# A change to a kernel

A Trainium2 kernel in raw Bass. Each change is traced through the code before it is run; then its result is given, and at the end why.

## The inputs

From the reference program:

~~~python
kernel_name = 'mk_gnn_preln_d1_gnn_r32_d9c630'
~~~

The reference program's inputs, by name, type and shape:

~~~text
x: float32 [500, 256]
src: int32 [16500]
dst: int32 [16500]
edge_attr_128: float32 [16500, 128]
edge_weight: float32 [16500]
L0_gnn_w1: float32 [256, 64]
L0_gnn_b1: float32 [64]
L0_gnn_kw1: float32 [128, 32]
L0_gnn_kb1: float32 [32]
L0_gnn_kw2: float32 [32, 4160]
L0_gnn_kb2: float32 [4160]
L0_gnn_w2: float32 [64, 256]
L0_gnn_b2: float32 [256]
L0_gnn_g_in: float32 [256]
L0_gnn_be_in: float32 [256]
L0_gnn_m_in: float32 [256]
L0_gnn_v_in: float32 [256]
L0_gnn_g_msg: float32 [64]
L0_gnn_be_msg: float32 [64]
L0_gnn_m_msg: float32 [64]
L0_gnn_v_msg: float32 [64]
L0_gnn_g_upd: float32 [64]
L0_gnn_be_upd: float32 [64]
L0_gnn_m_upd: float32 [64]
L0_gnn_v_upd: float32 [64]
L0_gnn_g_out: float32 [256]
L0_gnn_be_out: float32 [256]
L0_gnn_m_out: float32 [256]
L0_gnn_v_out: float32 [256]
~~~

## The kernel

This version passes the check below. Parts that the changes do not touch are left out, as marked.

~~~python
import concourse.bass as bass
from concourse import mybir
from contextlib import ExitStack
N, D, E, H, KH, DE = 500, 256, 16500, 64, 32, 128
P = 128
TILES = -(-E // P)
QT = 4
HT = QT // 2
GQ = 4
GT = QT * GQ
GROUPS = TILES // GT
assert TILES == GROUPS * GT + 1
FQUADS = GROUPS * GQ
QUADS = FQUADS + 1
PAIRS = 2 * FQUADS + 1
HALVES = 4
# ... lines 17 to 29 stand in the diff
    fp32, bf16, fp16, i32, u32 = (mybir.dt.float32, mybir.dt.bfloat16, mybir.dt.float16, mybir.dt.int32,
                                  mybir.dt.uint32)
    ALU = mybir.AluOpType
    ACT = mybir.ActivationFunctionType
    AX = mybir.AxisListType
    ds = bass.ds
    table = nc.dram_tensor("m_table", (2 * N, P), fp32).ap()
    with ExitStack() as ctx:
        def sb(name, shape, dt=fp32):
            return ctx.enter_context(nc.sbuf_tensor(name, shape, dt))
        def pb(name, shape, dt=fp32):
            return ctx.enter_context(nc.psum_tensor(name, shape, dt))
        def sem(name):
            return ctx.enter_context(nc.semaphore(name))
        xs = sb("xs", [NP, 2, 2, D])
        srcb = sb("srcb", [P, FQUADS * HT * P], fp16)
        srce = sb("srce", [P, TILES], i32)
        dste = sb("dste", [P, TILES], i32)
        tile_i = sb("tile_i", [P, TILES], i32)
        we = sb("we", [P, TILES])
        ea = sb("ea", [P, LEAD + 1, GT * P])
        ea_last = sb("ea_last", [P, P])
        w1s = sb("w1s", [P, 2, H])
        kw1s = sb("kw1s", [P, KH])
        kbd = sb("kbd", [P, CA, P])
        w2s = sb("w2s", [P, D])
# ... lines 56 to 62 stand in the diff
        sd = sb("sd", [P, 4])
        rs = sb("rs", [P, 4])
        nt = sb("nt", [P, 4])
        scl = sb("scl", [P, 4])
        bia = sb("bia", [P, 4])
        varo = sb("varo", [P, D])
        sdo = sb("sdo", [P, D])
        rso = sb("rso", [P, D])
        nto = sb("nto", [P, D])
        w2e = sb("w2e", [P, D])
        xb = sb("xb", [NP, 2, 2, D])
        st = sb("st", [NP, NC, 6])
        mv = sb("mv", [NP, NC, 2])
        lv = sb("lv", [NP, NC])
        lsd = sb("lsd", [NP, NC])
        lrs = sb("lrs", [NP, NC])
        lnt = sb("lnt", [NP, NC])
        lnb = sb("lnb", [NP, NC])
        h = sb("h", [NP, NC, D])
        lit = sb("lit", [P, 2, N])
        mt = sb("mt", [H, N])
        m3 = sb("m3", [NP, NC, 3, H], bf16)
        mrem = sb("mrem", [NP, NC, H])
        mrem2 = sb("mrem2", [NP, NC, H])
        mtab = sb("mtab", [NP, NC, 2, P])
        nid = sb("nid", [P, NC])
        par_i = sb("par_i", [P, TILES], i32)
        tpar_i = sb("tpar_i", [P, TILES], i32)
        par = sb("par", [P, TILES, 2])
        src2 = sb("src2", [P, TILES], i32)
        base = sb("base", [P, TILES])
        half_f = sb("half_f", [1, TILES + 3])
        half_i = sb("half_i", [1, TILES + 3], i32)
        rel = sb("rel", [P, TILES])
        off = sb("off", [P, TILES])
        off2 = sb("off2", [P, TILES])
# ... lines 99 to 129 stand in the diff
        h_ready = sem("h_ready")
        hT_ready = sem("hT_ready")
        li_ready = sem("li_ready")
        z_ready = sem("z_ready")
        mt_ready = sem("mt_ready")
        mT_ready = sem("mT_ready")
        m3_ready = sem("m3_ready")
        mtab_ready = sem("mtab_ready")
        table_sent = sem("table_sent")
        consts_ready = sem("consts_ready")
        bad_ready = sem("bad_ready")
        badsum_ready = sem("badsum_ready")
# ... lines 142 to 147 stand in the diff
        onehot_ready = sem("onehot_ready")
        front_done = sem("front_done")
        sm_ready = sem("sm_ready")
        rhs_ready = sem("rhs_ready")
        back_done = sem("back_done")
        prod_ready = sem("prod_ready")
        added = sem("added")
        sweep_done = sem("sweep_done")
        u_done = sem("u_done")
        updt_ready = sem("updt_ready")
        rows_ready = sem("rows_ready")
        w2e_ready = sem("w2e_ready")
        out_mm = sem("out_mm")
# ... lines 161 to 166 stand in the diff
            missed = eng.value_load(flag[0:1, 0:1], min_val=0, max_val=P)
            with eng.If(missed > 0):
                with eng.Fori(1, SWEEPS + 1) as s:
                    eng.wait_ge(sweep_done, s)
                    sweep(s)
                eng.wait_ge(sweep_done, SWEEPS + 1)
            eng.end_ifs()
# ... lines 174 to 200 stand in the diff
                sp.wait_ge(out_ready, 2 * c + 2)
                sp.dma_start(rows_of[:, c], outs[:, c]).then_inc(out_sent, 16)
# ... lines 203 to 232 stand in the diff
                            out=sg[:, slot, t, :], out_offset=None, in_=table,
                            in_offset=bass.IndirectOffsetOnAxis(ap=gfix[:, slot, t:t + 1].bitcast(u32), axis=0)
                        ).then_inc(gathered[slot], 16)
# ... lines 236 to 254 stand in the diff
                    gather(q)
                group(0, first=True)
                with pool.Fori(1, GROUPS - 1) as g:
                    group(g)
                group(GROUPS - 1, last=True)
# ... lines 260 to 272 stand in the diff
            act.wait_ge(scales_ready, 1)
            for c in range(NC):
                nc.scalar.activation(h[:, c, :], xs[:, c // 2, c % 2, :], ACT.Relu, scale=lrs[:, c:c + 1],
                                     bias=lnb[:, c:c + 1]).then_inc(h_ready, 1)
            act.wait_ge(scales_ready, 2)
            act.wait_ge(hT_ready, 1)
            for a in range(2):
                nc.scalar.activation(lit[:, a, :], pf[:, a, 0:N], ACT.Relu, scale=scl[:, a:a + 1],
                                     bias=bia[:, a:a + 1]).then_inc(li_ready, 1)
            act.wait_ge(z_ready, 1)
            nc.scalar.activation(mt[:], pa[0:H, 0, 0:N], ACT.Relu, scale=scl[0:H, 2:3],
                                 bias=bia[0:H, 2:3]).then_inc(mt_ready, 1)
# ... lines 285 to 294 stand in the diff
                        act.wait_ge(back_done, p0 + 2 * (qi - 1))
                    for t in range(HT):
                        for b in range(2):
                            ins = nc.scalar.activation(sm[:, pq, t, b, :], pf[:, pq, t * H:(t + 1) * H], ACT.Copy,
                                                       scale=par[:, ds(tile + t, 1), b])
                    ins.then_inc(sm_ready, 1)
                def take_products(qi, q, h, tiles=HT, first=False):
                    act.wait_ge(back_done, p0 + 2 * qi + (h + 1))
# ... lines 303 to 321 stand in the diff
            sweeps(act, sweep)
            act.wait_ge(u_done, 1)
            nc.scalar.activation(updt[:], pr[:, 0, 0:N // 2], ACT.Relu, scale=scl[:, 3:4],
                                 bias=bia[:, 3:4]).then_inc(updt_ready, 1)
        @block.vector
        def _(dve):
            done = [0]
            def step(ins):
                done[0] += 1
                ins.then_inc(dv, 1)
                dve.wait_ge(dv, done[0])
            def inverse_root(r, s, v, t):
                step(nc.vector.reciprocal(r, s))
                step(nc.vector.tensor_tensor(t, r, r, ALU.mult))
# ... lines 336 to 341 stand in the diff
            step(ins)
            for c in range(NC):
                ins = nc.vector.bn_aggr(mv[:, c, :], st[:, c, :])
            step(ins)
            step(nc.vector.tensor_scalar_add(lv[:], mv[:, :, 1], LN_EPS))
            dve.wait_ge(ld["cols"], 16)
            nc.vector.tensor_scalar_add(var[:], colp[:, 12:16], BN_EPS).then_inc(stats_ready, 1)
            dve.wait_ge(roots_ready, 1)
            dve.wait_ge(stats_ready, 1)
            inverse_root(lrs[:], lsd[:], lv[:], lnt[:])
            step(nc.vector.tensor_tensor(lnb[:], mv[:, :, 0], lrs[:], ALU.mult))
            nc.vector.tensor_scalar_mul(lnb[:], lnb[:], -1.0).then_inc(scales_ready, 1)
            inverse_root(rs[:], sd[:], var[:], nt[:])
            step(nc.vector.tensor_tensor(scl[:], colp[:, 0:4], rs[:], ALU.mult))
            step(nc.vector.tensor_copy(nt[:], colp[:, 8:12]))
            step(nc.vector.tensor_tensor(nt[:, 2:3], colp[:, 10:11], colp[:, 16:17], ALU.subtract))
            step(nc.vector.tensor_tensor(nt[:], nt[:], scl[:], ALU.mult))
            nc.vector.tensor_tensor(bia[:], colp[:, 4:8], nt[:], ALU.subtract).then_inc(scales_ready, 1)
# ... lines 360 to 370 stand in the diff
            step(nc.vector.tensor_copy(par[:, :, 1], par_i[:]))
            nc.vector.tensor_scalar(par[:, :, 0], par[:, :, 1], -1.0, 1.0, ALU.mult, ALU.add)
            nc.vector.tensor_scalar_mul(src2[:], srce[:], 2.0)
            step(nc.vector.tensor_single_scalar(tpar_i[:], tile_i[:], 1, op=ALU.bitwise_and))
            step(nc.vector.tensor_tensor(base[:], tile_i[:], tpar_i[:], ALU.subtract))
            step(nc.vector.tensor_scalar_mul(half_f[:, 0:TILES], base[0:1, :], 0.5))
            step(nc.vector.tensor_copy(half_i[:], half_f[:]))
            step(nc.vector.tensor_tensor(rel[:], dste[:], base[:], ALU.subtract))
            def slot_weights():
                for a in range(HALVES):
                    for b in range(2):
                        ins = nc.vector.scalar_tensor_tensor(out=wsel[:, :, b, a], in0=rel[:],
                                                             scalar=float(2 * a + b), in1=we[:],
                                                             op0=ALU.is_equal, op1=ALU.mult)
                return ins
            def half_weights():
                return nc.vector.tensor_tensor(wa[:], wsel[:, :, 0, :], wsel[:, :, 1, :], ALU.add)
            step(slot_weights())
            half_weights().then_inc(index_ready, 1)
            step(nc.vector.tensor_scalar_add(off[:], rel[:], -MID))
# ... lines 391 to 406 stand in the diff
            nc.vector.tensor_copy(mtab[:, :, 1, H:P], mp).then_inc(mtab_ready, 1)
            step(nc.vector.tensor_copy(m3[:, :, 0, :], mp))
            step(nc.vector.tensor_tensor(mrem[:], mp, m3[:, :, 0, :], ALU.subtract))
            step(nc.vector.tensor_copy(m3[:, :, 1, :], mrem[:]))
# ... lines 411 to 421 stand in the diff
            dve.wait_ge(cleared, 1)
            def sweep(s):
                f0, q0, p0, a0 = s * FQUADS, s * QUADS, s * PAIRS, s * TILES
                first_sweep = isinstance(s, int)
                def one_hot(qi, slot, chunks=range(NC), first=False):
                    if chunks[0] == 0 and not first:
                        dve.wait_ge(front_done, f0 + (qi - 3))
                    for c in chunks:
                        ins = nc.vector.tensor_scalar(oh[:, slot, c, :], srcb[0:NP, ds(qi * (HT * P), HT * P)],
                                                      nid[0:NP, c:c + 1], None, ALU.is_equal)
                    if chunks[-1] == NC - 1:
                        ins.then_inc(onehot_ready, 1)
                def outer(t0, qi, q, h, tiles=HT, first=False):
                    if h == 0:
                        dve.wait_ge(r_ready, q0 + (qi + 1))
                    if not first:
# ... lines 438 to 444 stand in the diff
                    dve.reg_load(regs[0:tiles], half_i[0:1, ds(t0, tiles)])
                    return [dve.snap(r, min_val=0, max_val=AW - HALVES) for r in regs[0:tiles]]
                def add(place, qi, q, t, first=False):
                    if t % HT == 0:
# ... lines 449 to 456 stand in the diff
                    for q in range(GQ):
                        qi, t0 = g * GQ + q, g * GT + q * QT
                        outers = 2 if not last or q < GQ - 2 else 1 if q == GQ - 2 else 0
                        one_hots = not last or q == 0
                        places = load_places(t0)
                        for t in range(QT):
                            add(places[t], qi, q, t, first and q == 0)
                            if t % HT == 0 and t // HT < outers:
                                outer(t0 + 2 * QT, qi + 2, q + 2, t // HT, HT if outers == 2 else 1)
# ... lines 466 to 472 stand in the diff
                    one_hot(q, q, first=True)
                for q in range(2):
                    for h in range(2):
# ... lines 476 to 482 stand in the diff
                    with dve.Fori(GROUPS - LEAD, GROUPS - 1) as g:
                        group(g)
                else:
                    with dve.Fori(1, GROUPS - 1) as g:
                        group(g)
                group(GROUPS - 1, last=True)
                add(load_places(TILES - 1, 1)[0], FQUADS, GQ, 0)
                dve.wait_ge(added, a0 + TILES)
            sweep(0)
            dve.sem_inc(sweep_done, 1)
            dve.wait_ge(flag_ready, 1)
            missed = dve.value_load(flag[0:1, 0:1], min_val=0, max_val=P)
            with dve.If(missed > 0):
                nc.vector.memset(am[:], 0.0)
                nc.vector.memset(base[:], float(-WIN))
                nc.vector.memset(half_f[:], float(-HALVES)).then_inc(win_step, 1)
                with dve.Fori(1, SWEEPS + 1) as s:
                    dve.wait_ge(sweep_done, s)
                    dve.wait_ge(win_step, s * 4 - 3)
                    nc.vector.tensor_scalar_add(half_f[:], half_f[:], float(HALVES))
                    nc.vector.tensor_scalar_add(base[:], base[:], float(WIN)).then_inc(win_step, 1)
# ... lines 504 to 512 left out
                    dve.sem_inc(sweep_done, 1)
            dve.end_ifs()
            dve.wait_ge(roots_ready, 2)
            inverse_root(rso[:], sdo[:], varo[:], nto[:])
            step(nc.vector.tensor_tensor(rso[:], rso[:], rowp[:, 0, :], ALU.mult))
            dve.wait_ge(ld["w2"], 32)
            nc.vector.tensor_tensor(w2e[:], w2s[:], rso[:], ALU.mult).then_inc(w2e_ready, 1)
            step(nc.vector.tensor_tensor(nto[:], rowp[:, 4, :], rowp[:, 2, :], ALU.subtract))
            step(nc.vector.tensor_tensor(nto[:], nto[:], rso[:], ALU.mult))
            step(nc.vector.tensor_tensor(nto[:], nto[:], rowp[:, 1, :], ALU.add))
            for c in range(NC):
                ins = nc.vector.tensor_tensor(xb[:, c // 2, c % 2, :], xs[:, c // 2, c % 2, :], nto[0:NP, :], ALU.add)
            step(ins)
            for c in range(NC):
                dve.wait_ge(out_mm, c + 1)
                nc.vector.tensor_tensor(outs[:, c // 2, c % 2, :], xb[:, c // 2, c % 2, :],
# ... lines 529 to 545 stand in the diff
                for a in range(2):
# ... lines 547 to 560 stand in the diff
                                          ident[0:H, 0:H])
            ins.then_inc(mT_ready, 1)
# ... lines 563 to 572 stand in the diff
                f0, q0, p0 = s * FQUADS, s * QUADS, s * PAIRS
                first_sweep = isinstance(s, int)
                def front(qi, slot, first=False):
                    pe.wait_ge(onehot_ready, f0 + (qi + 1))
                    if not first:
                        pe.wait_ge(sm_ready, f0 + (qi - 1))
                    pq = slot % 2
                    for t in range(HT):
                        for c in range(NC):
                            for part in range(3):
                                ins = nc.tensor.matmul(pf[:, pq, t * H:(t + 1) * H],
                                                       oh[:, slot, c, t * P:(t + 1) * P], m3[:, c, part, :],
                                                       start=c == 0 and part == 0, stop=c == NC - 1 and part == 2)
# ... lines 586 to 611 stand in the diff
                        if not (last and q == GQ - 1):
# ... lines 613 to 619 stand in the diff
                if first_sweep:
                    with pe.Fori(1, GROUPS - LEAD) as g:
                        group(g, edge=True)
                    with pe.Fori(GROUPS - LEAD, GROUPS - 1) as g:
                        group(g)
                else:
                    with pe.Fori(1, GROUPS - 1) as g:
                        group(g)
                group(GROUPS - 1, last=True)
# ... lines 629 to 638 stand in the diff
            pe.wait_ge(w2e_ready, 1)
            for c in range(2):
                for b in range(2):
                    nc.tensor.matmul(pa[0:NP, 2 * c + b, 0:D], updt[b * H:(b + 1) * H, c * NP:(c + 1) * NP],
                                     w2e[b * H:(b + 1) * H, :], start=True, stop=True).then_inc(out_mm, 1)
def kernel(x, src, dst, edge_attr_128, edge_weight, **params):
    import numpy as np
    import concourse.bacc as bacc
    from concourse import mybir as mb
    from concourse.bass_utils import run_bass_kernel_spmd
    p = {k[len("L0_gnn_"):]: np.asarray(v) for k, v in params.items()}
    src, dst, w = np.asarray(src), np.asarray(dst), np.asarray(edge_weight)
    pad = TILES * P - E
    src = np.concatenate([src, np.zeros(pad, src.dtype)])
    dst = np.concatenate([dst, np.repeat(dst[-1:], pad)])
    w = np.concatenate([w, np.zeros(pad, w.dtype)])
    kern = np.concatenate([p["kw2"], p["kb2"][None]]).reshape(C1, H + 1, H)
    wide = lambda v: np.concatenate([v, np.zeros(P - H, v.dtype)])
    twice = lambda v: np.concatenate([v, v])
    cols = [c for k in ("g", "be", "m", "v") for c in
            (p[k + "_in"][:P], p[k + "_in"][P:], wide(p[k + "_msg"]), twice(p[k + "_upd"]))] + [wide(p["b1"])]
    rows = [p[k + "_out"] for k in ("g", "be", "m", "v")] + [p["b2"], p["kb1"]]
    arrays = {
        "x": np.asarray(x),
        "src_row": src[:FQUADS * QT * P].reshape(FQUADS, 2, HT * P)[:, 1].reshape(1, -1),
        "src_col": src.reshape(TILES, P).T,
        "dst": dst.reshape(TILES, P).T,
        "tile_dst": dst[None, ::P],
        "w": w.reshape(TILES, P).T,
        "ea_t": np.concatenate([np.asarray(edge_attr_128), np.zeros((pad, DE), np.float32)]).T,
        "w1": p["w1"], "kw1": p["kw1"],
        "kmat": kern[:, 1:, :].transpose(2, 0, 1), "kmat0": kern[:, 0, :], "w2": p["w2"],
        "cols": np.stack(cols, axis=1), "rows": np.concatenate(rows)[None, :],
        "const": np.concatenate([np.eye(P), np.arange(P)[:, None]], axis=1).astype(np.float32),
# ... lines 673 to 676 left out
    args.append(nc.dram_tensor("out_x", (N, D), mb.dt.float32, kind="ExternalOutput").ap())
# ... lines 678 to 680 left out
~~~

## The check

Each version is built for the chip and then run in the instruction-level simulator with its race detector on. The run must end, and the outputs must be finite and agree with the reference within bounds. A version can fail by a data race, a semaphore race, a deadlock, NaN or inf, wrong values, a read of memory that it has not written, or a refusal by the build. The simulator fills memory that was never written with NaN and refuses most reads of bytes that still belong to an earlier tile.

## Change 1, to the kernel above

~~~diff
--- before.py
+++ after.py
@@ -17,13 +17,17 @@
 WIN = 2 * HALVES
 C1 = KH + 1
 RW = HALVES * C1
-TW = RW + 2 * HALVES
-CA = C1 + 2
+TW = RW + WIN
+ODD_B, MAIN, EVEN_B = 0, 2, C1 + 2
+CA = EVEN_B + 2
 AW = N // 2 + HALVES - 1
 NC, NP = 4, N // 4
 SWEEPS = -(-N // WIN)
-EARLY = 2
-LEAD = 3
+LEAD = 4
+BEFORE = LEAD + 1
+EDGE_STEPS = BEFORE + FQUADS - LEAD * GQ
+SRC_PARTS = (3 * GQ, 10, 10)
+assert sum(SRC_PARTS) == FQUADS
 BN_EPS = LN_EPS = 1e-5
 MID = (WIN - 1) / 2
 def gnn_kernel(nc, x, src_row, src_col, dst, tile_dst, w, ea_t, w1, kw1, kmat, kmat0, w2, cols, rows, const, out):
@@ -56,7 +60,6 @@
         colp = sb("colp", [P, 17])
         rowp = sb("rowp", [P, 5, D])
         kb1b = sb("kb1b", [P, KH])
-        kb1n = sb("kb1n", [P, KH])
         cst = sb("cst", [P, P + 1])
         ident, pcol = cst[:, 0:P], cst[:, P:P + 1]
         var = sb("var", [P, 4])
@@ -99,31 +102,34 @@
         worst = sb("worst", [P, 1])
         bad = sb("bad", [P, 1])
         ones = sb("ones", [P, 1])
+        root_of_one = sb("root_of_one", [P, 1])
         flag = sb("flag", [1, 1], i32)
         wsel = sb("wsel", [P, TILES, 2, HALVES])
         wa = sb("wa", [P, TILES, HALVES])
-        rsb = sb("rsb", [P, TILES, KH])
-        rq = sb("rq", [P, GQ, QT, C1])
+        rsb = sb("rsb", [P, TILES, C1])
+        rq = sb("rq", [P, GQ, QT, H])
         oh = sb("oh", [NP, GQ, NC, HT * P], bf16)
         sg = sb("sg", [P, GQ, HT, P])
         sm = sb("sm", [P, 2, HT, 2, H])
         gfix = sb("gfix", [P, GQ, HT], i32)
         rhs = sb("rhs", [P, 2, QT, C1, HALVES])
-        prod = sb("prod", [P, GQ, HT, TW])
+        prod = sb("prod", [P, GQ, HT * TW])
         am = sb("am", [P, CA, AW])
-        updt = sb("updt", [P, N // 2])
-        outs = sb("outs", [NP, 2, 2, D])
+        updt = lit[:, 0, 0:N // 2]
+        outs = h[:].rearrange("p (c b) d -> p c b d", b=2)
         pf = pb("pf", [P, 2, 512])
         pr = pb("pr", [P, 2, 512])
         pa = pb("pa", [P, 4, 512])
-        ld = {k: sem("ld_" + k) for k in ("x", "src0", "src1", "srce", "dst", "tile", "w", "w1", "kw1", "k", "w2",
+        ld = {k: sem("ld_" + k) for k in ("x", "src0", "src1", "src2", "srce", "dst", "tile", "w", "w1", "kw1", "k", "w2",
                                           "cols", "rows", "kb1", "cst", "ea_last")}
-        ea_pre = [sem(f"ea_pre{i}") for i in range(LEAD)]
+        ea_first = [sem(f"ea_first{i}") for i in range(GQ)]
+        ea_pre = [sem(f"ea_pre{i}") for i in range(1, LEAD)]
         ea_in = [sem(f"ea_in{i}") for i in range(GQ)]
         gathered = [sem(f"gathered{i}") for i in range(GQ)]
         dv = sem("dv")
         win_step = sem("win_step")
         cleared = sem("cleared")
+        ones_ready = sem("ones_ready")
         stats_ready = sem("stats_ready")
         roots_ready = sem("roots_ready")
         scales_ready = sem("scales_ready")
@@ -142,6 +148,7 @@
         flag_ready = sem("flag_ready")
         index_ready = sem("index_ready")
         index_fixed = sem("index_fixed")
+        last_gather = sem("last_gather")
         edge_done = sem("edge_done")
         edge_taken = sem("edge_taken")
         r_ready = sem("r_ready")
@@ -161,6 +168,10 @@
         out_ready = sem("out_ready")
         out_sent = sem("out_sent")
         block = ctx.enter_context(nc.Block())
+        def steps_taken(qi, edge):
+            if not edge:
+                return EDGE_STEPS
+            return max(BEFORE + qi - 2, BEFORE) if isinstance(qi, int) else qi + (BEFORE - 2)
         def sweeps(eng, sweep):
             sweep(0)
             eng.wait_ge(flag_ready, 1)
@@ -174,27 +185,32 @@
         @block.sync
         def _(sp):
             sp.dma_start(xs[:], x.rearrange("(c p b) d -> p c b d", p=NP, b=2)).then_inc(ld["x"], 16)
+            sp.dma_start(kw1s[:], kw1).then_inc(ld["kw1"], 16)
             sp.dma_start(colp[:], cols).then_inc(ld["cols"], 16)
-            sp.dma_start(cst[:], const).then_inc(ld["cst"], 16)
-            sp.dma_start(kw1s[:], kw1).then_inc(ld["kw1"], 16)
+            for q in range(GQ):
+                sp.dma_start(ea[:, 0, q * QT * P:(q + 1) * QT * P],
+                             ea_t[:, q * QT * P:(q + 1) * QT * P]).then_inc(ea_first[q], 16)
             sp.dma_start(w1s[:], w1.rearrange("(a p) k -> p a k", p=P)).then_inc(ld["w1"], 16)
-            for g in range(LEAD):
-                sp.dma_start(ea[:, g, :], ea_t[:, g * GT * P:(g + 1) * GT * P]).then_inc(ea_pre[g], 16)
             sp.dma_start(ea_last[:], ea_t[:, (TILES - 1) * P:]).then_inc(ld["ea_last"], 16)
+            for g in range(1, LEAD):
+                sp.dma_start(ea[:, g, :], ea_t[:, g * GT * P:(g + 1) * GT * P]).then_inc(ea_pre[g - 1], 16)
             def load_quad(g, q):
                 col = g * (GT * P) + q * (QT * P)
                 sp.dma_start(ea[:, LEAD, q * QT * P:(q + 1) * QT * P],
                              ea_t[:, ds(col, QT * P)]).then_inc(ea_in[q], 16)
+            sp.wait_ge(table_sent, 16)
             for q in range(GQ):
                 load_quad(LEAD, q)
             sp.wait_ge(cleared, 2)
             for b in range(2):
-                sp.dma_start(kbd[b * H:(b + 1) * H, 0:C1, b * H:(b + 1) * H], kmat).then_inc(ld["k"], 16)
-                sp.dma_start(kbd[0:C1, C1 + b, b * H:(b + 1) * H], kmat0).then_inc(ld["k"], 16)
+                to = slice(b * H, (b + 1) * H)
+                sp.dma_start(kbd[to, MAIN:MAIN + C1, to], kmat).then_inc(ld["k"], 16)
+                sp.dma_start(kbd[0:C1, EVEN_B + b, to], kmat0).then_inc(ld["k"], 16)
+                sp.dma_start(kbd[H:H + C1, ODD_B + b, to], kmat0).then_inc(ld["k"], 16)
                 sp.dma_start(w2s[b * H:(b + 1) * H, :], w2).then_inc(ld["w2"], 16)
             with sp.Fori(LEAD, GROUPS - 1) as g:
                 for q in range(GQ):
-                    sp.wait_ge(edge_done, g * GQ + (q + 2))
+                    sp.wait_ge(edge_done, g * GQ + (q + (BEFORE - LEAD * GQ + 1)))
                     load_quad(g + 1, q)
             rows_of = out.rearrange("(c p b) d -> p c b d", p=NP, b=2)
             for c in range(2):
@@ -203,30 +219,24 @@
             sp.wait_ge(out_sent, 32)
         @block.gpsimd
         def _(pool):
-            half = LEAD * GQ * HT * P
-            pool.dma_start(srcb[:, 0:half], src_row[:, 0:half].to_broadcast([P, half])).then_inc(ld["src0"], 16)
-            pool.dma_start(srcb[:, half:],
-                           src_row[:, half:].to_broadcast([P, FQUADS * HT * P - half])).then_inc(ld["src1"], 16)
+            def load_src(part):
+                cols = slice(sum(SRC_PARTS[:part]) * HT * P, sum(SRC_PARTS[:part + 1]) * HT * P)
+                pool.dma_start(srcb[:, cols], src_row[:, cols].to_broadcast([P, SRC_PARTS[part] * HT * P])
+                               ).then_inc(ld[f"src{part}"], 16)
+            load_src(0)
             nc.gpsimd.memset(am[:], 0.0).then_inc(cleared, 1)
             nc.gpsimd.memset(kbd[:], 0.0).then_inc(cleared, 1)
             pool.wait_ge(consts_ready, 1)
             def sweep(s):
                 q0, p0 = s * QUADS, s * PAIRS
                 first_sweep = isinstance(s, int)
-                def fix_indices(t0, qi, slot, tiles=HT, first=False):
-                    if not first:
-                        pool.wait_ge(back_done, p0 + 2 * (qi - 3) - 1)
+                def fix_indices(t0, slot, tiles=HT):
                     nc.gpsimd.tensor_tensor(gfix[:, slot, 0:tiles], src2[:, ds(t0, tiles)], par_i[:, ds(t0, tiles)],
                                             ALU.add).then_inc(index_fixed, 1)
-                def make_r(t0, qi, slot, fixed, tiles=QT, first=False):
-                    if first_sweep:
-                        pool.wait_ge(edge_taken, QUADS if tiles == 1 else qi + 2)
+                def wait_to_gather(qi, first=False):
+                    pool.wait_ge(index_fixed, q0 + (qi + 1))
                     if not first:
-                        pool.wait_ge(back_done, p0 + 2 * (qi - 3))
-                    pool.wait_ge(index_fixed, q0 + fixed)
-                    nc.gpsimd.tensor_tensor(rq[:, slot, 0:tiles, 0:KH], rsb[:, ds(t0, tiles), :],
-                                            kb1b[:].unsqueeze(1).to_broadcast([P, tiles, KH]),
-                                            ALU.add).then_inc(r_ready, 1)
+                        pool.wait_ge(back_done, p0 + 2 * (qi - 4) + 1)
                 def gather(slot, tiles=HT):
                     for t in range(tiles):
                         pool.indirect_dma_start(
@@ -236,19 +246,20 @@
                 def group(g, first=False, last=False):
                     for q in range(GQ):
                         qi, t0 = g * GQ + q, g * GT + q * QT
-                        slot, tiles = (q + 3) % GQ, HT
-                        if last and q > 0:
-                            tiles = 1 if q == 1 else 0
-                        if tiles:
-                            fix_indices(t0 + 3 * QT, qi + 3, slot, tiles, first and q == 0)
-                        if not (last and q == GQ - 1):
-                            make_r(t0 + 2 * QT, qi + 2, (q + 2) % GQ, qi + 4 if tiles else QUADS,
-                                   1 if last and q == GQ - 2 else QT, first and q < 2)
-                        gather(slot, tiles)
-                for q in range(GQ - 1):
-                    fix_indices(q * QT, q, q, first=True)
-                for q in range(2):
-                    make_r(q * QT, q, q, GQ - 1, first=True)
+                        if last and q > 1:
+                            continue
+                        wait_to_gather(qi + 3, first and q == 0)
+                        if last and q == 1:
+                            pool.sem_inc(last_gather, 1)
+                        else:
+                            pool.wait_ge(gathered[q], s * (GROUPS * 16 * HT + 16 * (q == 0)) + (g + 1) * (16 * HT))
+                            fix_indices(t0 + GQ * QT, q, 1 if last else HT)
+                        gather((q + 3) % GQ, 1 if last and q == 1 else HT)
+                        if first and first_sweep and q < 2:
+                            load_src(q + 1)
+                for q in range(GQ):
+                    fix_indices(q * QT, q)
+                wait_to_gather(GQ - 1, first=True)
                 if first_sweep:
                     pool.wait_ge(table_sent, 16)
                 for q in range(GQ - 1):
@@ -260,13 +271,14 @@
             sweeps(pool, sweep)
         @block.scalar
         def _(act):
+            act.dma_start(cst[:], const).then_inc(ld["cst"], 16)
             act.dma_start(srce[:], src_col).then_inc(ld["srce"], 16)
             act.dma_start(dste[:], dst).then_inc(ld["dst"], 16)
             act.dma_start(tile_i[:], tile_dst.to_broadcast([P, TILES])).then_inc(ld["tile"], 16)
             act.dma_start(we[:], w).then_inc(ld["w"], 16)
             act.dma_start(kb1b[:], rows[:, 5 * D:].to_broadcast([P, KH])).then_inc(ld["kb1"], 16)
-            act.dma_start(rowp[:].rearrange("p a d -> p (a d)"),
-                          rows[:, 0:5 * D].to_broadcast([P, 5 * D])).then_inc(ld["rows"], 16)
+            act.wait_ge(ones_ready, 1)
+            nc.scalar.activation(root_of_one[:], ones[:], ACT.Sqrt)
             act.wait_ge(stats_ready, 1)
             nc.scalar.activation(lsd[:], lv[:], ACT.Sqrt)
             nc.scalar.activation(sd[:], var[:], ACT.Sqrt).then_inc(roots_ready, 1)
@@ -285,10 +297,19 @@
             act.wait_ge(mtab_ready, 1)
             act.dma_start(table.rearrange("(c p b2 b) k -> p c (b2 b k)", c=2, b2=2, b=2),
                           mtab[:].rearrange("p (c b2) b k -> p c (b2 b k)", c=2)).then_inc(table_sent, 16)
+            act.dma_start(rowp[:].rearrange("p a d -> p (a d)"),
+                          rows[:, 0:5 * D].to_broadcast([P, 5 * D])).then_inc(ld["rows"], 16)
             act.wait_ge(rows_ready, 1)
             nc.scalar.activation(sdo[:], varo[:], ACT.Sqrt).then_inc(roots_ready, 1)
             def sweep(s):
                 f0, p0, t0 = s * FQUADS, s * PAIRS, s * TILES
+                first_sweep = isinstance(s, int)
+                def take_r(tile, qi, slot, steps, tiles=QT, first=False):
+                    act.wait_ge(edge_taken, steps)
+                    if not first:
+                        act.wait_ge(back_done, p0 + 2 * (qi - 3))
+                    nc.scalar.activation(rq[:, slot, 0:tiles, 0:C1], rsb[:, ds(tile, tiles), :],
+                                         ACT.Relu).then_inc(r_ready, 1)
                 def place_messages(qi, tile, pq, first=False):
                     act.wait_ge(front_done, f0 + (qi + 1))
                     if not first:
@@ -303,19 +324,29 @@
                     if not first:
                         act.wait_ge(added, t0 + QT * (qi - 1))
                     slot = 2 * (q % 2) + h
-                    nc.scalar.copy(prod[:, slot, 0:tiles, :].rearrange("p t n -> p (t n)"),
-                                   pa[:, slot, 0:tiles * TW]).then_inc(prod_ready, 1)
-                def group(g, first=False, last=False):
+                    nc.scalar.copy(prod[:, slot, 0:tiles * TW], pa[:, slot, 0:tiles * TW]).then_inc(prod_ready, 1)
+                def group(g, first=False, last=False, edge=False):
                     for q in range(GQ):
                         qi, tile = g * GQ + q, g * GT + q * QT
                         if not (last and q == GQ - 1):
                             place_messages(qi + 1, tile + QT + HT, (q + 1) % 2, first and q == 0)
+                        if not (last and q == GQ - 1):
+                            take_r(tile + 2 * QT, qi + 2, (q + 2) % GQ, steps_taken(qi, edge),
+                                   1 if last and q == GQ - 2 else QT, first and q < 2)
                         for h in range(2):
                             take_products(qi, q, h, first=first and q < 2)
+                for q in range(2):
+                    take_r(q * QT, q, q, BEFORE, first=True)
                 place_messages(0, HT, 0, first=True)
-                group(0, first=True)
-                with act.Fori(1, GROUPS - 1) as g:
-                    group(g)
+                group(0, first=True, edge=first_sweep)
+                if first_sweep:
+                    with act.Fori(1, GROUPS - LEAD) as g:
+                        group(g, edge=True)
+                    with act.Fori(GROUPS - LEAD, GROUPS - 1) as g:
+                        group(g)
+                else:
+                    with act.Fori(1, GROUPS - 1) as g:
+                        group(g)
                 group(GROUPS - 1, last=True)
                 take_products(FQUADS, GQ, 0, 1)
             act.wait_ge(index_ready, 1)
@@ -336,6 +367,7 @@
                 step(nc.vector.tensor_tensor(t, t, v, ALU.mult))
                 step(nc.vector.tensor_scalar(t, t, -0.5, 1.5, ALU.mult, ALU.add))
                 step(nc.vector.tensor_tensor(r, r, t, ALU.mult))
+            nc.vector.memset(ones[:], 1.0).then_inc(ones_ready, 1)
             dve.wait_ge(ld["x"], 16)
             for c in range(NC):
                 ins = nc.vector.bn_stats(st[:, c, :], xs[:, c // 2, c % 2, :])
@@ -360,11 +392,10 @@
             dve.wait_ge(ld["cst"], 16)
             for c in range(NC):
                 nc.vector.tensor_scalar(nid[:, c:c + 1], pcol, 2.0, float(2 * NP * (c // 2) + c % 2), ALU.mult, ALU.add)
-            nc.vector.memset(ones[:], 1.0)
             nc.vector.memset(mtab[:], 0.0)
             nc.vector.memset(half_f[:], 0.0)
-            nc.vector.memset(pa[:, 2:4, 0:HT * TW], 0.0)
-            step(nc.vector.memset(rq[:, :, :, KH:C1], 1.0))
+            nc.vector.memset(rsb[:, :, KH:C1], 1.0)
+            step(nc.vector.memset(rq[:], 0.0))
             for k in ("srce", "dst", "tile", "w"):
                 dve.wait_ge(ld[k], 16)
             step(nc.vector.tensor_single_scalar(par_i[:], dste[:], 1, op=ALU.bitwise_and))
@@ -391,16 +422,14 @@
             step(nc.vector.tensor_tensor(off2[:], off[:], off[:], ALU.mult))
             step(nc.vector.reduce_max(worst[:], off2[:], AX.X))
             nc.vector.tensor_scalar(bad[:], worst[:], MID * MID + 0.5, None, ALU.is_gt).then_inc(bad_ready, 1)
+            dve.sem_inc(consts_ready, 1)
+            def take_edge_layer(t0, number, bank, tiles=QT):
+                dve.wait_ge(edge_done, number + 1)
+                nc.vector.tensor_tensor(
+                    rsb[:, ds(t0, tiles), 0:KH], pr[:, bank, 0:tiles * KH].rearrange("p (t c) -> p t c", c=KH),
+                    kb1b[:].unsqueeze(1).to_broadcast([P, tiles, KH]), ALU.add).then_inc(edge_taken, 1)
             dve.wait_ge(ld["kb1"], 16)
-            step(nc.vector.tensor_scalar_mul(kb1n[:], kb1b[:], -1.0))
-            dve.sem_inc(consts_ready, 1)
-            def take_edge_layer(t0, order, pq, tiles=QT):
-                dve.wait_ge(edge_done, order + 1)
-                nc.vector.tensor_tensor(
-                    rsb[:, ds(t0, tiles), :], pr[:, pq, 0:tiles * KH].rearrange("p (t c) -> p t c", c=KH),
-                    kb1n[:].unsqueeze(1).to_broadcast([P, tiles, KH]), ALU.max).then_inc(edge_taken, 1)
-            for i in range(EARLY):
-                take_edge_layer(i * QT, i, i % 2)
+            take_edge_layer(0, 0, 0, GT)
             dve.wait_ge(mT_ready, 1)
             mp = pa[0:NP, 1, 0:NC * H].rearrange("p (c k) -> p c k", k=H)
             nc.vector.tensor_copy(mtab[:, :, 0, 0:H], mp)
@@ -411,11 +440,10 @@
             step(nc.vector.tensor_tensor(mrem2[:], mrem[:], m3[:, :, 1, :], ALU.subtract))
             nc.vector.tensor_copy(m3[:, :, 2, :], mrem2[:]).then_inc(m3_ready, 1)
             dve.wait_ge(badsum_ready, 1)
-            step(nc.vector.tensor_copy(flag[:], pa[0:1, 0, 0:1]))
-            nc.vector.memset(pa[:, 0:2, 0:HT * TW], 0.0).then_inc(flag_ready, 1)
-            for i in range(EARLY, LEAD * GQ):
-                take_edge_layer(i * QT, i, i % 2)
-            take_edge_layer((TILES - 1), LEAD * GQ, (LEAD * GQ) % 2, 1)
+            nc.vector.tensor_copy(flag[:], pa[0:1, 0, 0:1]).then_inc(flag_ready, 1)
+            for g in range(1, LEAD):
+                take_edge_layer(g * GT, g, g % 2, GT)
+            take_edge_layer(TILES - 1, LEAD, LEAD % 2, 1)
             dve.wait_ge(ld["rows"], 16)
             nc.vector.tensor_scalar_add(varo[:], rowp[:, 3, :], BN_EPS).then_inc(rows_ready, 1)
             regs = [dve.alloc_register(f"half{t}") for t in range(QT)]
@@ -438,7 +466,7 @@
                         dve.wait_ge(back_done, p0 + 2 * (qi - 2) + (h + 1))
                     at = slice(h * HT, h * HT + tiles)
                     nc.vector.tensor_tensor(
-                        rhs[:, q % 2, at], rq[:, q % GQ, at].unsqueeze(3).to_broadcast([P, tiles, C1, HALVES]),
+                        rhs[:, q % 2, at], rq[:, q % GQ, at, 0:C1].unsqueeze(3).to_broadcast([P, tiles, C1, HALVES]),
                         wa[:, ds(t0 + h * HT, tiles), :].unsqueeze(2).to_broadcast([P, tiles, C1, HALVES]),
                         ALU.mult).then_inc(rhs_ready, 1)
                 def load_places(t0, tiles=QT):
@@ -449,8 +477,9 @@
                         dve.wait_ge(prod_ready, p0 + 2 * qi + (t // HT + 1))
                     if not (first and t == 0 and first_sweep):
                         dve.wait_ge(added, a0 + QT * qi + t)
-                    win = am[:, :, ds(place, HALVES)]
-                    got = prod[:, 2 * (q % 2) + t // HT, t % HT, :]
+                    blocks = slice(ODD_B, EVEN_B) if t % 2 else slice(MAIN, CA)
+                    win = am[:, blocks, ds(place, HALVES)]
+                    got = prod[:, 2 * (q % 2) + t // HT, t % HT * TW:(t % HT + 1) * TW]
                     nc.vector.tensor_tensor(win, win, got.rearrange("p (c a) -> p c a", a=HALVES),
                                             ALU.add).then_inc(added, 1)
                 def group(g, first=False, last=False, edge=False):
@@ -466,7 +495,7 @@
                             if t % HT == 1 and one_hots:
                                 one_hot(qi + 3, (q + 3) % GQ, range(t - 1, t + 1), first and q == 0)
                         if edge:
-                            take_edge_layer(t0 + LEAD * GT, qi + (LEAD * GQ + 1), (q + 1) % 2)
+                            take_edge_layer(t0 + LEAD * GT, qi + BEFORE, (q + BEFORE) % 2)
                 if first_sweep:
                     dve.wait_ge(ld["src0"], 16)
                 for q in range(GQ - 1):
@@ -476,7 +505,8 @@
                         outer(q * QT, q, q, h, first=True)
                 group(0, first=True, edge=first_sweep)
                 if first_sweep:
-                    dve.wait_ge(ld["src1"], 16)
+                    for part in (1, 2):
+                        dve.wait_ge(ld[f"src{part}"], 16)
                 if first_sweep:
                     with dve.Fori(1, GROUPS - LEAD) as g:
                         group(g, edge=True)
@@ -529,17 +559,19 @@
                                         pa[0:NP, c, 0:D], ALU.add).then_inc(out_ready, 1)
         @block.tensor
         def _(pe):
-            def edge_layer(order, ea_quad, pq, tiles=QT, first=False):
-                if not first:
-                    pe.wait_ge(edge_taken, order - 1)
+            def edge_layer(number, ea_tiles, bank, first_tile=0, tiles=QT):
+                if not isinstance(number, int) or number >= 2:
+                    pe.wait_ge(edge_taken, number - 1)
                 for t in range(tiles):
-                    ins = nc.tensor.matmul(pr[:, pq, t * KH:(t + 1) * KH], ea_quad[:, t * P:(t + 1) * P], kw1s[:],
-                                           start=True, stop=True)
-                ins.then_inc(edge_done, 1)
-            def early_edge_layer(i):
-                if i % GQ == 0:
-                    pe.wait_ge(ea_pre[i // GQ], 16)
-                edge_layer(i, ea[:, i // GQ, (i % GQ) * QT * P:(i % GQ + 1) * QT * P], i % 2, first=i < 2)
+                    ins = nc.tensor.matmul(pr[:, bank, (first_tile + t) * KH:(first_tile + t + 1) * KH],
+                                           ea_tiles[:, t * P:(t + 1) * P], kw1s[:], start=True, stop=True)
+                return ins
+            def first_quad(q):
+                pe.wait_ge(ea_first[q], 16)
+                return edge_layer(0, ea[:, 0, q * QT * P:(q + 1) * QT * P], 0, q * QT)
+            pe.wait_ge(ld["kw1"], 16)
+            first_quad(0)
+            first_quad(1)
             pe.wait_ge(ld["cst"], 16)
             for c in range(NC):
                 pe.wait_ge(h_ready, c + 1)
@@ -547,14 +579,13 @@
                     ins = nc.tensor.transpose(pf[:, a, c * NP:(c + 1) * NP], h[:, c, a * P:(a + 1) * P],
                                               ident[0:NP, 0:NP])
             ins.then_inc(hT_ready, 1)
+            first_quad(2)
             pe.wait_ge(ld["w1"], 16)
             for a in range(2):
                 pe.wait_ge(li_ready, a + 1)
                 ins = nc.tensor.matmul(pa[0:H, 0, 0:N], w1s[:, a, :], lit[:, a, :], start=a == 0, stop=a == 1)
             ins.then_inc(z_ready, 1)
-            pe.wait_ge(ld["kw1"], 16)
-            for i in range(EARLY):
-                early_edge_layer(i)
+            first_quad(3).then_inc(edge_done, 1)
             pe.wait_ge(mt_ready, 1)
             for c in range(NC):
                 ins = nc.tensor.transpose(pa[0:NP, 1, c * H:(c + 1) * H], mt[:, c * NP:(c + 1) * NP],
@@ -563,10 +594,11 @@
             pe.wait_ge(consts_ready, 1)
             pe.wait_ge(bad_ready, 1)
             nc.tensor.matmul(pa[0:1, 0, 0:1], bad[:], ones[:], start=True, stop=True).then_inc(badsum_ready, 1)
-            for i in range(EARLY, LEAD * GQ):
-                early_edge_layer(i)
+            for g in range(1, LEAD):
+                pe.wait_ge(ea_pre[g - 1], 16)
+                edge_layer(g, ea[:, g, :], g % 2, tiles=GT).then_inc(edge_done, 1)
             pe.wait_ge(ld["ea_last"], 16)
-            edge_layer(LEAD * GQ, ea_last, (LEAD * GQ) % 2, 1)
+            edge_layer(LEAD, ea_last, LEAD % 2, tiles=1).then_inc(edge_done, 1)
             pe.wait_ge(m3_ready, 1)
             pe.wait_ge(flag_ready, 1)
             def sweep(s):
@@ -586,26 +618,29 @@
                     ins.then_inc(front_done, 1)
                 def back(g, qi, q, tiles=QT, first=False):
                     pq, slot = q % 2, q % GQ
-                    for t in range(tiles):
-                        h = t // HT
-                        if t == 0:
+                    for h in range(-(-tiles // HT)):
+                        n = min(tiles, HT)
+                        if h == 0:
                             visits = (g + 1) * (16 * HT) if tiles == QT else GROUPS * 16 * HT + 16
                             pe.wait_ge(gathered[slot], s * (GROUPS * 16 * HT + 16 * (slot == 0)) + visits)
-                        if t == HT:
+                            pe.wait_ge(r_ready, q0 + (qi + 1))
+                        else:
                             pe.wait_ge(sm_ready, f0 + (qi + 1))
-                        if t % HT == 0:
-                            pe.wait_ge(rhs_ready, p0 + 2 * qi + (h + 1))
-                        if t % HT == 0 and not first:
+                        pe.wait_ge(rhs_ready, p0 + 2 * qi + (h + 1))
+                        if not first:
                             pe.wait_ge(prod_ready, p0 + 2 * qi + (h - 3))
-                        bank = pa[:, 2 * pq + h, (t % HT) * TW:(t % HT + 1) * TW]
-                        messages = sg[:, slot, t, :] if h == 0 else sm[:, pq, t - HT].rearrange("p b k -> p (b k)")
-                        nc.tensor.matmul(bank[:, 0:RW], messages, rhs[:, pq, t].rearrange("p c a -> p (c a)"),
-                                         start=True, stop=True)
-                        ins = nc.tensor.matmul(bank[0:C1, RW:TW], rq[:, slot, t, :],
-                                               wsel[:, ds(g * GT + (q * QT + t), 1), :, :]
-                                               .rearrange("p t b a -> p (t b a)"), start=True, stop=True)
-                        if t % HT == HT - 1 or t == tiles - 1:
-                            ins.then_inc(back_done, 1)
+                        bank = pa[:, 2 * pq + h, :]
+                        for i in range(n):
+                            messages = sg[:, slot, i, :] if h == 0 else sm[:, pq, i].rearrange("p b k -> p (b k)")
+                            at = i * (RW + 2 * WIN)
+                            nc.tensor.matmul(bank[:, at:at + RW], messages,
+                                             rhs[:, pq, h * HT + i].rearrange("p c a -> p (c a)"),
+                                             start=True, stop=True)
+                        nc.tensor.matmul(bank[:, RW:RW + n * WIN],
+                                         rq[:, slot, h * HT:(h + 1) * HT, :].rearrange("p t c -> p (t c)"),
+                                         wsel[:, ds(g * GT + (q * QT + h * HT), n), :, :]
+                                         .rearrange("p t b a -> p (t b a)"),
+                                         start=True, stop=True).then_inc(back_done, 1)
                 def group(g, first=False, last=False, edge=False):
                     for q in range(GQ):
                         qi = g * GQ + q
@@ -613,7 +648,8 @@
                             front(qi + 1, (q + 1) % GQ, first=first and q == 0)
                         if edge:
                             pe.wait_ge(ea_in[q], (g + 1) * 16)
-                            edge_layer(qi + (LEAD * GQ + 1), ea[:, LEAD, q * QT * P:(q + 1) * QT * P], (q + 1) % 2)
+                            edge_layer(qi + BEFORE, ea[:, LEAD, q * QT * P:(q + 1) * QT * P],
+                                       (q + BEFORE) % 2).then_inc(edge_done, 1)
                         back(g, qi, q, first=first and q < 2)
                 front(0, 0, first=True)
                 group(0, first=True, edge=first_sweep)
@@ -629,10 +665,10 @@
                 back(GROUPS - 1, FQUADS, GQ, 1)
             sweeps(pe, sweep)
             pe.wait_ge(sweep_done, 1)
-            pe.wait_ge(ld["k"], 64)
+            pe.wait_ge(ld["k"], 96)
             for c in range(CA):
-                rows_in = P if c < C1 else C1
-                ins = nc.tensor.matmul(pr[:, 0, 0:N // 2], kbd[0:rows_in, c, :], am[0:rows_in, c, 0:N // 2],
+                rows = slice(H, H + C1) if c < MAIN else slice(0, P if c < EVEN_B else C1)
+                ins = nc.tensor.matmul(pr[:, 0, 0:N // 2], kbd[rows, c, :], am[rows, c, 0:N // 2],
                                        start=c == 0, stop=c == CA - 1)
             ins.then_inc(u_done, 1)
             pe.wait_ge(updt_ready, 1)
~~~

### Trace

1. Hunks in diff order.
 - Constants: TW=140, ODD_B/MAIN/EVEN_B=0/2/35, CA=37, LEAD=4, BEFORE=5, EDGE_STEPS=21, SRC_PARTS=12+10+10.
 - Buffers: kb1n goes, root_of_one comes; rsb gets 33 columns, rq rows 64 wide, prod is flat; updt aliases lit, outs aliases h.
 - Semaphores: src2, ea_first, ea_pre now over `range(1, LEAD)`, ones_ready, last_gather.
 - SP: new load order, wait on table_sent, kbd layout, edge_done offset.
 - Pool: srcb in three parts; the r computation leaves; index fixing runs four quads ahead.
 - ACT: cst load, warming Sqrt, rowp later, take_r.
 - DVE: memsets, edge layers with 16 tiles in a bank, src waits, blocks in `add`.
 - PE: first_quad, group layers, one bias matmul per half, final loop over `rows`.

2. Space, in bytes per partition. xs 4096, srcb 16384, four index/weight arrays 2064, ea 40960, ea_last 512, w1s 512, kw1s 128, kbd 18944, w2s 1024: 84624. colp to var 5848, five small ones 80, varo to w2e 5120, xb 4096, statistics 208: 99976. h 4096, lit 4000, mt 2000, m3 1536, mrem pair 2048, mtab 4096, nid 16: 117768. par_i, tpar_i, par, src2, base 3096, half pair 1056, rel/off/off2 1548, scalars 20: 123488. wsel 4128, wa 2064, rsb 17028, rq 4096, oh 8192, sg 4096, sm 2048, gfix 32, rhs 4224, prod 4480, am 37·253·4=37444: 211320. The Trainium skill's SBUF page gives about 208 KiB usable, 212992. Rounding each tensor to 32 bytes adds about 840, giving 212160. It fits, with under 1 KiB left; the builder's own small constants are unseen, which is a residual risk.

3. Bank layout in `back`. Tile 0 main is at 0:132, the bias at `RW:RW + n * WIN` = 132:148, tile 1 main at 148:280. The copy takes 0:280, or 0:140 for the last tile, and all of it is written. Does removal of the `pa` memset leave unwritten partitions? The bias lhsT is `rq[:, slot, h*HT:(h+1)*HT, :]`, 128 columns, so all 128 output partitions are written. rq padding is zeroed by `step(nc.vector.memset(rq[:], 0.0))`. Closed.

4. Meaning of the blocks. The even tile's r is on output rows 0:33, the odd tile's on 64:97. Even `got` is 33 main then 2 bias, added to blocks 2..36; odd `got` is 2 bias then 33 main, added to 0..34. The cross terms (rows 64+ of even bias, rows 0:63 of odd bias) are finite. The end reads `slice(H, H + C1)` for c<2 and 0:33 for c≥35, so it skips them. kmat0 is placed at `kbd[H:H + C1, ODD_B + b, to]` and `kbd[0:C1, EVEN_B + b, to]`. Six ld["k"] loads make 96. For the lone tile, n=1 and lhsT includes rq tile 1 of quad 28: old but written, and it lands only on rows 64+.

5. Final loop legality: K=33 from partition 64 is an allowed row start. The skill's PSUM page warns of different row tiles writing one bank together. Here c=0,1 use rows from 64, c=2..34 the full array, c=35,36 rows from 0; full-array matmuls separate the two row tiles. Local `rows` shadows the parameter only inside the PE function, which does not use the parameter.

6. Edge layers. 16·32=512 columns fill exactly one bank. Layer 2 (bank 0) waits edge_taken≥1, layer 3 ≥2, layer 4 ≥3. In the sweep, number qi+5 waits qi+4, so layer qi+3, the bank's last user, has been taken. DVE waits edge_done≥qi+6. Numbers end at 20, so edge_taken ends at 21=EDGE_STEPS. The ea refill for g=4, q waits 4·4+q−10=6+q, which is layer q+5 done: the reader of that slot. At g=6, q=3 it waits 17, layer 16 (qi=11, group 2 of the edge loop), then loads group 7. Correct.

7. take_r. Can ACT read rsb early? Full quad k≥16 (16 to 31) needs edge_taken≥k−10; with k=qi+2 the wait is qi+3, or 21. For qi=14 it is 17 against 6 needed. Column 32 is `memset(rsb[:, :, KH:C1], 1.0)`, stepped before any edge_taken. relu(pr+kb1) equals the former max(pr,−b)+b, and relu(1)=1.

8. Could that wait deadlock? At qi=16 it asks 21, met at the end of DVE step 15. That needs PE layer 20, issued in PE step 15 before back(15), which needs ACT only through step 15. At qi=3 it asks 6, met at the end of DVE step 0. The initial two ask 5: DVE takes layers 0..4 before the sweep, and PE issues them before waiting m3_ready. No cycle.

9. rq reuse: quad qi+2 overwrites slot (qi−2)%4 after back_done≥2(qi−1), both halves of back(qi−2), which follow the DVE read through rhs_ready. r_ready counts 2+31=33=QUADS, and the last take_r reads tile 112+8+8=128.

10. Pool. Four fixes, then one per step: 4+28+1=33. At step qi the wait is index_fixed≥qi+4, already issued. gfix slot q is rewritten after gathered[q]≥(g+1)·32, so quad qi's two gathers have read it. sg slot reuse waits back_done≥2(qi−1)+1, the h=0 half, which alone reads sg. Final: quad 32 asks back_done≥57, back(28) h=0. last_gather has no waiter and blocks nothing. Each gathered wait asks the full total, with no later gather on that slot issued yet.

11. srcb: group 0 one-hots reach quad 6, inside part 0's 12. Parts 1 and 2 are issued at Pool steps 0 and 1; beside index fixes and gathers that Pool itself has already issued, step 1 needs only back(0) h=0. DVE waits for both after group 0, with those loads already reachable.

12. consts_ready now follows `bad`, whose write is not stepped. PE also waits bad_ready. Pool needs src2 and par_i, written before stepped operations that end with reduce_max. `ones` is written first, and ACT waits ones_ready.

13. Aliases. lit's last reader is the z matmul; updt is written after u_done on the same PE, and the skill's tensor page says matmuls complete in program order. h is read by the PE transposes; outs is written after out_mm. Both close.

14. Front PSUM. flag is copied before `flag_ready`, now on the copy itself, and PE waits it and m3_ready before back writes pa. SP's table_sent wait comes after the ea_pre issues, so layers 1..3 do not depend on it. rowp is issued before ACT waits rows_ready.

15. Weighing: no ordering fault, bad count or wrong index was found. The riskiest new access is the full-width bias matmul feeding odd blocks, closed by `rows = slice(H, H + C1) if c < MAIN` together with the odd kmat0 load. The main remaining doubt is the tight SBUF total. The forecast is a pass.

Verdict before the run: it passes the check (chance of passing: 84 in 100).

### Result

The version failed with a data race.

~~~text
PsumBankConflict: PSUM bank conflict (core 0): PE WRITE(pr) and the earlier PE WRITE(pr) both use PSUM bank 2, partitions 0-31, and nothing orders them: the earlier instruction is PE instruction #1108 and engine PE is only synchronized with PE instructions through #1106. PSUM collision: two Tensor Engine matmuls from different row tiles (stationary operands at SBUF partitions 64 and 0, tiling mode 64x128) write the same PSUM bank quadrant (partitions 0-127 and 0-127) without ordering. The PE array runs different row tiles of one tiling mode concurrently; on trn2 this is NRT error 1004 (PSUM_COLLISION) at 4 or more fp32 columns per matmul and silently wrong sums at 1-2 columns.
Prior Instruction I-5938 :  PE Matmult out=[dt.float32@pr_set:[[1024, 128], [1, 250]]] in=[dt.float32@am_set+599357:[[9361, 33], [1, 250]], dt.float32@kbd_set+303232:[[4736, 33], [1, 128]]] start_tensor_calc=False stop_tensor_calc=False tile_size=(64, 128) tile_position=(64, 0) 
Current Instruction I-5972 :  PE Matmult out=[dt.float32@pr_set:[[1024, 128], [1, 250]]] in=[dt.float32@am_set+8855:[[9361, 33], [1, 250]], dt.float32@kbd_set+4480:[[4736, 33], [1, 128]]] start_tensor_calc=False stop_tensor_calc=False tile_size=(64, 128) tile_position=(0, 0) 
Prior Instruction Traceback:
  File 
~~~

## Trying a fix

The message names two accumulating matmuls into `pr`, bank 2, by their SBUF rows. The prior one has `am` offset 599357 = 64·9361 + 253 and `kbd` offset 303232 = 64·4736 + 128: c=1, rows 64 to 96, tile position (64, 0). The current one has offsets 8855 = 35·253 and 4480 = 35·128: c=35, rows 0 to 32, tile position (0, 0). Both have tile size (64, 128). The new `rows = slice(H, H + C1)` line created the first row tile. Step 5 saw both but took the full-array matmuls between them as ordering; the message counts synchronization only through #1106. The traceback is cut. A repair must remove the differing row tiles. Using all 128 rows does so: `kbd` is zero outside the loaded blocks and `am` is finite, whereas a wait would split the group.

~~~diff
--- before.py
+++ after.py
@@ -668,6 +668,5 @@
             pe.wait_ge(ld["k"], 96)
             for c in range(CA):
-                rows = slice(H, H + C1) if c < MAIN else slice(0, P if c < EVEN_B else C1)
-                ins = nc.tensor.matmul(pr[:, 0, 0:N // 2], kbd[rows, c, :], am[rows, c, 0:N // 2],
+                ins = nc.tensor.matmul(pr[:, 0, 0:N // 2], kbd[:, c, :], am[:, c, 0:N // 2],
                                        start=c == 0, stop=c == CA - 1)
             ins.then_inc(u_done, 1)
~~~

All 37 matmuls become full-array, so no two row tiles meet in bank 2. The new rows add cross terms times zero: `memset(kbd[:], 0.0)` covers every block, and `am` is cleared and gains only written products, with `rq` padding zeroed. No wait, count or buffer changes. The other split-row loop, over `updt`, writes a separate `pa` bank for each matmul. What remains is a later fault hidden in the output stage or a wrong value. Chance of passing: 91 in 100.

The patched version passed the check.

The pass bears out the fault in `rows` and shows no second one in the simulator; the patched version was not run on a chip. It cures the fault: all 37 matmuls use one full-height tile, and the odd and even blocks stay. Widening c=35,36 was not needed. "a wait would split the group" is false: `start` and `stop` mark the accumulation, and a wait changes neither. So "A repair must remove the differing row tiles" is too strict: a real wait between the two row tiles would also order them.

## Why change 1 failed

The Trainium skill's PSUM page decides the case: different row tiles may not access one bank at the same time, and software has to synchronise them. Before the change, every matmul of this loop started at partition 0, so the bank saw no second row position.

Harm on a chip is unclear: overlapping writes give error 1004, but full-height matmuls stand between the two row tiles (not run).

The trace in hindsight. Step 5 went wrong. It found the two row tiles, cited the PSUM page's warning, and then closed with "full-array matmuls separate the two row tiles". It named no wait for that separation, and the loop has none. Step 13's program-order completion would not have supplied the order, because the PSUM page reports collisions between TensorE writes from different row tiles.

Asking what an accumulating matmul over all 128 rows would add was the useful check: the zeros in `kbd` make the cross terms of `am` harmless, so the slice at partition 64 was not needed for the sums.

Step 15's "no ordering fault" falls with step 5. The byte total in step 2 recounts to 211320, and the counts in steps 6 to 10 hold on recount.

To carry over. When a change makes matmuls that write one PSUM bank and quadrant, in one accumulation or not, start at different SBUF partitions with fewer than 128 rows, list the row tile and tiling mode of each and require a real wait or an explicit drain between different row tiles of one tiling mode, or give them all one row tile or separate banks; matmuls issued in between are not a proven order.
